# Decoder layer with self-attention, cross-attention, MLP, then gated cross-attention

A Trainium2 kernel in Tile, and a series of changes to it. Each change is traced through the code, then its result is given.

The kernel keeps 16 batches of 128 tokens as four groups of four in `x`. `attend` runs self-attention and cross-attention for each group and, after the MLP, gated cross-attention; matmuls and transposes run on the tensor engine, and the vector, scalar and gpsimd engines do the elementwise work. `mlp` makes 16 steps (four groups by four blocks of 512 hidden units) with seven block products per 512 by 512 product: the hidden products pass through bank `mm0`, while the seven output products of a group stay in `sc`, `pt` and `mm1` over its four steps. Weights arrive by DMA in the six slots of tag `w`, which they share with the transposed tokens `T_C{g}`. Dependencies between accesses to a tile, and the order of first writes within a tag, order the engines.

## The inputs

The reference program's inputs, by name, type and shape:

~~~text
x: float32 [16, 128, 512]
ctx_2048: float32 [16, 128, 512]
mask_1x1xSxS2_fc1: float32 [1, 1, 128, 128]
mask_Bx1xSxS2_ff1: float32 [16, 1, 128, 128]
mask_BxS2_bf1: bool [16, 128]
L0_xattn_ln1_s: float32 [512]
L0_xattn_ln1_b: float32 [512]
L0_xattn_w_qkv: float32 [512, 1536]
L0_xattn_b_qkv: float32 [1536]
L0_xattn_w_ao: float32 [512, 512]
L0_xattn_b_ao: float32 [512]
L0_xattn_ln2_s: float32 [512]
L0_xattn_ln2_b: float32 [512]
L0_xattn_w_q: float32 [512, 512]
L0_xattn_b_q: float32 [512]
L0_xattn_w_kv: float32 [512, 1024]
L0_xattn_b_kv: float32 [1024]
L0_xattn_w_co: float32 [512, 512]
L0_xattn_b_co: float32 [512]
L0_xattn_ln3_s: float32 [512]
L0_xattn_ln3_b: float32 [512]
L0_xattn_w1: float32 [512, 2048]
L0_xattn_b1: float32 [2048]
L0_xattn_w2: float32 [2048, 512]
L0_xattn_b2: float32 [512]
L1_xattn_Wq: float32 [512, 512]
L1_xattn_Wk: float32 [512, 512]
L1_xattn_Wv: float32 [512, 512]
L1_xattn_Wo: float32 [512, 512]
L1_xattn_ln_gamma: float32 [512]
L1_xattn_ln_beta: float32 [512]
L1_xattn_gate: float32 [1]
~~~

## The kernel

This version passes the check below.

~~~python
import math
from collections import deque
from contextlib import ExitStack
import concourse.bass as bass
import concourse.tile as tile
from concourse import mybir
from concourse.masks import make_identity
from concourse._compat import with_exitstack
F32 = mybir.dt.float32
U8 = mybir.dt.uint8
AF = mybir.ActivationFunctionType
ALU = mybir.AluOpType
AX = mybir.AxisListType
P = 128
NB = 16
S = 128
H = 512
NH = 16
HD = 32
KC = H // P
GB = 4
NG = NB // GB
TG = GB * S
NF = 4 * H // P
EPS = 1e-5
SCALE = 1.0 / math.sqrt(HD)
MASKED = 1e30
@with_exitstack
def decoder_then_gated_cross_attention(ctx: ExitStack, tc: tile.TileContext, a: dict, out: bass.AP):
    nc = tc.nc
    cpool = ctx.enter_context(tc.tile_pool(name="const", bufs=1))
    wpool = ctx.enter_context(tc.tile_pool(name="weights", bufs=6))
    work = ctx.enter_context(tc.tile_pool(name="work", bufs=1))
    psum = ctx.enter_context(tc.tile_pool(name="psum", bufs=1, space=bass.MemoryType.PSUM))
    flip = [0]
    def ps(tag, name):
        if tag == "mm":
            flip[0] ^= 1
            tag = f"mm{flip[0]}"
        return psum.tile([P, 512], F32, tag=tag, name=name, bufs={"sc": 4, "pt": 2}.get(tag, 1))
    turn = [0]
    def copy_out(dst, src):
        turn[0] += 1
        if turn[0] % 2:
            nc.scalar.copy(dst, src)
        else:
            nc.vector.tensor_copy(dst, src)
    def load_tokens(ap, g, name, tag, pool, bufs=1):
        t = pool.tile([P, GB, H], F32, tag=tag, name=f"{name}{g}", bufs=bufs)
        nc.sync.dma_start(out=t, in_=ap[g * GB : (g + 1) * GB].rearrange("b s d -> s b d"))
        return t
    def load_weight(ap, r0, c0, name):
        t = wpool.tile([P, KC, H], F32, tag="w", name=name)
        nc.sync.dma_start(out=t, in_=ap[r0 : r0 + H, c0 : c0 + H].rearrange("(k p) n -> p k n", p=P))
        return t
    def load_row(ap, name):
        t = work.tile([P, H], F32, tag="row", name=name, bufs=2)
        nc.sync.dma_start(out=t, in_=ap.partition_broadcast(P))
        return t
    ident = cpool.tile([P, P], F32, tag="ident", name="ident")
    make_identity(nc, ident)
    mhalf = cpool.tile([P, GB], F32, tag="mhalf", name="mhalf")
    nc.gpsimd.memset(mhalf, -0.5)
    x = [load_tokens(a["x"], 0, "x", "x0", cpool)]
    vectors = [
        ("ln1_s", a["L0_xattn_ln1_s"]), ("ln1_b", a["L0_xattn_ln1_b"]), ("b_qk", a["L0_xattn_b_qkv"][0 : 2 * H]),
        ("ln2_s", a["L0_xattn_ln2_s"]), ("ln2_b", a["L0_xattn_ln2_b"]), ("b_q", a["L0_xattn_b_q"]),
        ("b_k", a["L0_xattn_b_kv"][0:H]), ("ln3_s", a["L0_xattn_ln3_s"]), ("ln3_b", a["L0_xattn_ln3_b"]),
        ("b1", a["L0_xattn_b1"]), ("gamma", a["L1_xattn_ln_gamma"]), ("beta", a["L1_xattn_ln_beta"]),
    ]
    nrow = sum(ap.shape[0] for _, ap in vectors) // P
    vrows = cpool.tile([nrow, P], F32, tag="vrows", name="vrows")
    at, row = {}, 0
    for name, ap in vectors:
        n = ap.shape[0] // P
        nc.scalar.dma_start(out=vrows[row : row + n, :], in_=ap.rearrange("(c p) -> c p", p=P))
        at[name] = row
        row += n
    vcols = cpool.tile([P, nrow], F32, tag="vcols", name="vcols")
    tv = ps("mm", "tv")
    nc.tensor.transpose(tv[:, 0:nrow], vrows, ident[0:nrow, 0:nrow])
    nc.vector.tensor_copy(vcols, tv[:, 0:nrow])
    def col(name, c):
        i = at[name] + c
        return vcols[:, i : i + 1]
    w = {}
    w["sq"] = load_weight(a["L0_xattn_w_qkv"], 0, 0, "w_sq")
    w["sk"] = load_weight(a["L0_xattn_w_qkv"], 0, H, "w_sk")
    w["sv"] = load_weight(a["L0_xattn_w_qkv"], 0, 2 * H, "w_sv")
    bv_row = load_row(a["L0_xattn_b_qkv"][2 * H : 3 * H], "bv_row")
    bo_row = load_row(a["L0_xattn_b_ao"], "bao_row")
    ms1 = cpool.tile([P, S], F32, tag="ms1", name="ms1")
    ma1 = cpool.tile([P, S], F32, tag="ma1", name="ma1")
    def mask_terms(ms, ma):
        nc.vector.tensor_scalar(ma, ms, 1.0, -10000.0, ALU.subtract, ALU.mult)
        nc.vector.tensor_scalar(ms, ms, -SCALE, None, ALU.mult)
    nc.scalar.dma_start(out=ms1, in_=a["mask_1x1xSxS2_fc1"][0, 0])
    mask_terms(ms1, ma1)
    mrow8 = cpool.tile([NB, S], U8, tag="mrow8", name="mrow8")
    nc.scalar.dma_start(out=mrow8, in_=a["mask_BxS2_bf1"])
    mrow = cpool.tile([NB, S], F32, tag="mrow", name="mrow")
    nc.vector.tensor_copy(mrow, mrow8)
    some = cpool.tile([NB, 1], F32, tag="some", name="some")
    nc.vector.tensor_reduce(some, mrow, AX.X, ALU.max)
    nc.vector.reciprocal(some, some)
    nc.vector.tensor_scalar(mrow, mrow, some, None, ALU.mult)
    tm = ps("mm", "tm")
    nc.tensor.transpose(tm[:, 0:NB], mrow, ident[0:NB, 0:NB])
    mcol = cpool.tile([P, NB], F32, tag="mcol", name="mcol")
    nc.vector.tensor_copy(mcol, tm[:, 0:NB])
    gate = cpool.tile([P, 1], F32, tag="gate", name="gate")
    nc.scalar.dma_start(out=gate, in_=a["L1_xattn_gate"].partition_broadcast(P))
    nc.scalar.activation(gate, gate, AF.Tanh)
    w["so"] = load_weight(a["L0_xattn_w_ao"], 0, 0, "w_ao")
    for g in range(1, NG):
        x.append(load_tokens(a["x"], g, "x", f"x{g}", cpool))
    def load_enc(g):
        return load_tokens(a["ctx_2048"], g, "enc", "enc", work, bufs=2)
    def normalize(src, dst, name, batches=range(GB)):
        for b in batches:
            mv = work.tile([P, 2], F32, tag="mv", name=f"mv_{name}_{b}", bufs=4)
            st = work.tile([P, 6], F32, tag="st", name=f"st_{name}_{b}", bufs=4)
            nc.vector.bn_stats(st, src[:, b, :])
            nc.vector.bn_aggr(mv, st)
            rstd = work.tile([P, 1], F32, tag="rstd", name=f"rstd_{name}_{b}", bufs=4)
            nc.vector.tensor_scalar(rstd, mv[:, 1:2], EPS, None, ALU.add)
            nc.gpsimd.tensor_tensor(rstd, rstd, mhalf[:, 0:1], ALU.pow)
            nc.vector.tensor_scalar(dst[:, b, :], src[:, b, :], mv[:, 0:1], rstd, ALU.subtract, ALU.mult)
    def ln_tile(name):
        return work.tile([P, GB, H], F32, tag="ln", name=f"ln_{name}")
    def act_tile(name):
        return work.tile([P, KC, TG], F32, tag="actT", name=f"T_{name}")
    def transpose_chunk(t, src, k, name, scale=None, bias=None):
        tp = ps("mm", f"tp_{name}_{k}")
        for b in range(GB):
            nc.tensor.transpose(tp[:, b * S : (b + 1) * S], src[:, b, k * P : (k + 1) * P], ident)
        if scale is None:
            copy_out(t[:, k, :], tp)
        else:
            nc.scalar.activation(t[:, k, :], tp, AF.Identity, bias=col(bias, k), scale=col(scale, k))
    def project_chunk(t, wt, actT, c, name, bias=None, bias0=0):
        mm = ps("mm", f"mm_{name}_{c}")
        for k in range(KC):
            nc.tensor.matmul(mm, wt[:, k, c * P : (c + 1) * P], actT[:, k, :], start=(k == 0), stop=(k == KC - 1))
        if bias is None:
            copy_out(t[:, c, :], mm)
        else:
            nc.scalar.activation(t[:, c, :], mm, AF.Identity, bias=col(bias, bias0 + c))
    def values_chunk(v, wt, actT, b, name, bias_row=None, keep=None):
        mm = ps("mm", f"mm_{name}_{b}")
        for k in range(KC):
            nc.tensor.matmul(mm, actT[:, k, b * S : (b + 1) * S], wt[:, k, :], start=(k == 0), stop=(k == KC - 1))
        if keep is None:
            nc.vector.tensor_tensor(v[:, b, :], mm, bias_row, ALU.add)
        else:
            nc.vector.tensor_scalar(v[:, b, :], mm, keep[:, b : b + 1], None, ALU.mult)
    def qkv_tiles(sec):
        sec.q = work.tile([P, KC, TG], F32, tag="qT", name=f"q_{sec.name}", bufs=2)
        sec.k = work.tile([P, KC, TG], F32, tag="kT", name=f"k_{sec.name}", bufs=2)
        sec.v = work.tile([P, GB, H], F32, tag="v", name=f"v_{sec.name}", bufs=2)
    class Section:
        pass
    class Batch:
        def __init__(self, sec, b):
            self.sec, self.b, self.name = sec, b, f"{sec.name}_{b}"
            self.sc, self.s, self.mn, self.sum, self.pT = {}, {}, {}, {}, {}
    def scores(bt):
        sec, t = bt.sec, slice(bt.b * S, (bt.b + 1) * S)
        for j in range(GB):
            bt.sc[j] = ps("sc", f"sc_{bt.name}_{j}")
        for c in range(KC):
            for j in range(GB):
                r = slice(j * HD, (j + 1) * HD)
                nc.tensor.matmul(
                    bt.sc[j][:, c * S : (c + 1) * S], sec.q[r, c, t], sec.k[r, c, t], start=True, stop=True
                )
    def scale_unit(bt, j):
        s = work.tile([P, KC, S], F32, tag="s", name=f"s_{bt.name}_{j}", bufs=6)
        bt.s[j] = s
        bt.sec.scale_mask(s, bt.sc.pop(j).rearrange("p (c k) -> p c k", k=S), bt.b)
    def exp_unit(bt, j):
        s = bt.s[j]
        mn = work.tile([P, KC], F32, tag="mn", name=f"mn_{bt.name}_{j}", bufs=4)
        sm = work.tile([P, KC], F32, tag="sum", name=f"sum_{bt.name}_{j}", bufs=4)
        nc.vector.tensor_reduce(mn, s, AX.X, ALU.min)
        for c in range(KC):
            nc.scalar.activation(
                s[:, c, :], s[:, c, :], AF.Exp, bias=mn[:, c : c + 1], scale=-1.0, accum_out=sm[:, c : c + 1]
            )
        bt.sum[j] = sm
    def norm_unit(bt, j):
        s, sm = bt.s[j], bt.sum.pop(j)
        nc.vector.reciprocal(sm, sm)
        nc.gpsimd.tensor_tensor(s, s, sm.unsqueeze(2).to_broadcast([P, KC, S]), ALU.mult)
    def turn_unit(bt, j):
        s = bt.s.pop(j)
        tp = ps("pt", f"pt_{bt.name}_{j}")
        for c in range(KC):
            nc.tensor.transpose(tp[:, c * S : (c + 1) * S], s[:, c, :], ident)
        pT = work.tile([P, KC, S], F32, tag="pT", name=f"pT_{bt.name}_{j}", bufs=6)
        copy_out(pT.rearrange("p c q -> p (c q)"), tp)
        bt.pT[j] = pT
    def mix(bt):
        sec, b = bt.sec, bt.b
        av = ps("mm", f"av_{bt.name}")
        for c in range(KC):
            for j in range(GB):
                h = c * GB + j
                nc.tensor.matmul(
                    av[j * HD : (j + 1) * HD, c * S : (c + 1) * S], sec.v[:, b, h * HD : (h + 1) * HD],
                    bt.pT[j][:, c, :], start=True, stop=True,
                )
        mT = work.tile([P, KC, S], F32, tag="mT", name=f"mT_{bt.name}", bufs=2)
        copy_out(mT.rearrange("p c q -> p (c q)"), av)
        bt.mT = mT
    def out_project(bt):
        mm = ps("mm", f"mo_{bt.name}")
        for c in range(KC):
            nc.tensor.matmul(mm, bt.mT[:, c, :], bt.sec.w_o[:, c, :], start=(c == 0), stop=(c == KC - 1))
        bt.sec.finish(mm, bt.b)
    def attend(sections, prepared):
        jobs = deque()
        def fill(n):
            for _ in range(min(n, len(jobs))):
                jobs.popleft()()
        if not prepared:
            sections[0].normalize(range(GB))
            jobs.extend(sections[0].jobs())
            fill(len(jobs))
        scored, turned, mixed = deque(), deque(), deque()
        if len(sections) > 1:
            sections[1].normalize(range(GB))
        for i, sec in enumerate(sections):
            if i + 1 < len(sections):
                jobs.extend(sections[i + 1].jobs())
            total, done = len(jobs), 0
            for b in range(GB):
                bt = Batch(sec, b)
                for m in range(GB):
                    step = b * GB + m
                    if m == 0:
                        scores(bt)
                    if m < 2:
                        scale_unit(bt, 2 * m)
                        scale_unit(bt, 2 * m + 1)
                    sec.add_mask(bt.s[m], b)
                    want = total * (step + 1) // (GB * GB)
                    fill(want - done)
                    done = want
                    if scored:
                        norm_unit(*scored[-1])
                    exp_unit(bt, m)
                    scored.append((bt, m))
                    if len(scored) > 2:
                        turn_unit(*scored.popleft())
                    if m == 2 and turned:
                        mix(turned[0])
                    if m == 3 and turned:
                        out_project(turned.popleft())
                turned.append(bt)
                if b == GB - 1 and i + 2 < len(sections):
                    sections[i + 2].normalize(range(GB))
        norm_unit(*scored[-1])
        while scored:
            turn_unit(*scored.popleft())
        while turned:
            mix(turned[0])
            out_project(turned.popleft())
    def bcast_rows(ap):
        return ap.unsqueeze(1).to_broadcast([P, KC, S])
    def residual(g):
        def finish(mm, b):
            nc.vector.tensor_tensor(x[g][:, b, :], x[g][:, b, :], mm, ALU.add)
        return finish
    def add_row(g, row_):
        for b in range(GB):
            nc.gpsimd.tensor_tensor(x[g][:, b, :], x[g][:, b, :], row_, ALU.add)
    class SelfAttention(Section):
        def __init__(self, g):
            self.g, self.name = g, f"A{g}"
            self.finish = residual(g)
        def normalize(self, batches):
            self.ln = ln_tile(self.name)
            normalize(x[self.g], self.ln, self.name, batches)
            add_row(self.g, bo_row)
        def jobs(self):
            n, ln = self.name, self.ln
            lnT = act_tile(n)
            qkv_tiles(self)
            self.w_o = w["so"]
            out = [lambda k=k: transpose_chunk(lnT, ln, k, n, "ln1_s", "ln1_b") for k in range(KC)]
            out += [lambda c=c: project_chunk(self.q, w["sq"], lnT, c, f"q_{n}", "b_qk", 0) for c in range(KC)]
            out += [lambda c=c: project_chunk(self.k, w["sk"], lnT, c, f"k_{n}", "b_qk", KC) for c in range(KC)]
            out += [lambda b=b: values_chunk(self.v, w["sv"], lnT, b, f"v_{n}", bv_row) for b in range(GB)]
            return out
        def scale_mask(self, s, sc, b):
            nc.vector.tensor_tensor(s, sc, bcast_rows(ms1), ALU.mult)
        def add_mask(self, s, b):
            nc.gpsimd.tensor_tensor(s, s, bcast_rows(ma1), ALU.add)
    class CrossAttention(Section):
        def __init__(self, g):
            self.g, self.name = g, f"B{g}"
            self.finish = residual(g)
        def normalize(self, batches):
            if self.g == 0:
                w["ck"] = load_weight(a["L0_xattn_w_kv"], 0, 0, "w_ck")
                w["cv"] = load_weight(a["L0_xattn_w_kv"], 0, H, "w_cv")
                w["bcv"] = load_row(a["L0_xattn_b_kv"][H : 2 * H], "bcv_row")
                w["bco"] = load_row(a["L0_xattn_b_co"], "bco_row")
            self.enc = load_enc(self.g)
            self.ln = ln_tile(self.name)
            normalize(x[self.g], self.ln, self.name, batches)
            add_row(self.g, w["bco"])
        def jobs(self):
            g, n, ln = self.g, self.name, self.ln
            if g == 0:
                w["cq"] = load_weight(a["L0_xattn_w_q"], 0, 0, "w_cq")
                w["co"] = load_weight(a["L0_xattn_w_co"], 0, 0, "w_co")
            self.ms = work.tile([P, GB, S], F32, tag="ms", name=f"ms_{g}", bufs=2)
            self.ma = work.tile([P, GB, S], F32, tag="ma", name=f"ma_{g}", bufs=2)
            nc.sync.dma_start(
                out=self.ms, in_=a["mask_Bx1xSxS2_ff1"][g * GB : (g + 1) * GB, 0].rearrange("b q k -> q b k")
            )
            mask_terms(self.ms, self.ma)
            encT = act_tile(f"e{g}")
            lnT = []
            qkv_tiles(self)
            self.w_o = w["co"]
            def turn_ln(k):
                if k == 0:
                    lnT.append(act_tile(n))
                transpose_chunk(lnT[0], ln, k, n, "ln2_s", "ln2_b")
            out = [lambda k=k: transpose_chunk(encT, self.enc, k, f"e{g}") for k in range(KC)]
            out += [lambda c=c: project_chunk(self.k, w["ck"], encT, c, f"k_{n}", "b_k", 0) for c in range(KC)]
            out += [lambda b=b: values_chunk(self.v, w["cv"], encT, b, f"v_{n}", w["bcv"]) for b in range(GB)]
            out += [lambda k=k: turn_ln(k) for k in range(KC)]
            out += [lambda c=c: project_chunk(self.q, w["cq"], lnT[0], c, f"q_{n}", "b_q", 0) for c in range(KC)]
            return out
        def scale_mask(self, s, sc, b):
            nc.vector.tensor_tensor(s, sc, bcast_rows(self.ms[:, b, :]), ALU.mult)
        def add_mask(self, s, b):
            nc.gpsimd.tensor_tensor(s, s, bcast_rows(self.ma[:, b, :]), ALU.add)
    HF = TG // 2
    def halves(t):
        return [[t[:, 2 * i : 2 * i + 2, j * HF : (j + 1) * HF] for j in range(2)] for i in range(2)]
    def quarter(pool, tag, name, bufs):
        return pool.tile([P, 2, HF], F32, tag=tag, name=name, bufs=bufs)
    def weight_sums(wt, t, eng):
        (b11, b12), (b21, b22) = halves(wt)
        t2, t3, t4 = (t[:, n] for n in range(3))
        eng.tensor_tensor(t3, b22, b12, ALU.subtract)
        eng.tensor_tensor(b12, b12, b11, ALU.subtract)
        eng.tensor_tensor(t2, b22, b12, ALU.subtract)
        eng.tensor_tensor(t4, t2, b21, ALU.subtract)
        return [b11, b21, b22, t4, b12, t2, t3]
    def token_sums(xt, s3, s2, s4, eng):
        (x11, x21), (x12, x22) = halves(xt)
        eng.tensor_tensor(s3, x11, x21, ALU.subtract)
        eng.tensor_tensor(x21, x21, x22, ALU.add)
        eng.tensor_tensor(s2, x21, x11, ALU.subtract)
        eng.tensor_tensor(s4, x12, s2, ALU.subtract)
        return [x11, x12, s4, x22, x21, s2, s3]
    NI = 4
    steps = [(g, i) for g in range(NG) for i in range(NI)]
    def mlp(after_last):
        b2_row = load_row(a["L0_xattn_b2"], "b2_row")
        db1 = cpool.tile([P, NF], F32, tag="db1", name="db1")
        for i in range(NI):
            c0 = at["b1"] + i * KC
            nc.vector.tensor_tensor(
                db1[:, 2 * i : 2 * i + 2], vcols[:, c0 + 2 : c0 + 4], vcols[:, c0 : c0 + 2], ALU.subtract
            )
        def prepare(g):
            ln = ln_tile(f"C{g}")
            normalize(x[g], ln, f"C{g}")
            add_row(g, b2_row)
            return ln
        def turn(g, ln):
            t = wpool.tile([P, KC, TG], F32, tag="w", name=f"T_C{g}")
            for k in range(KC):
                transpose_chunk(t, ln, k, f"C{g}", "ln3_s", "ln3_b")
            s3, s2, s4 = (quarter(work, "pT", f"sx{n}_{g}", 6) for n in range(3))
            return token_sums(t, s3, s2, s4, nc.gpsimd)
        def load(n):
            g, i = steps[n]
            w1 = load_weight(a["L0_xattn_w1"], 0, i * H, f"w1_{g}_{i}")
            w2 = load_weight(a["L0_xattn_w2"], i * H, 0, f"w2_{g}_{i}")
            t1 = work.tile([P, 3, 2, HF], F32, tag="v", name=f"t1_{n}", bufs=2)
            t2 = work.tile([P, 3, 2, HF], F32, tag="enc", name=f"t2_{n}", bufs=2)
            return weight_sums(w1, t1, nc.vector), weight_sums(w2, t2, nc.vector)
        def hidden_product(n, p, left, right, h):
            g, i = steps[n]
            mm = psum.tile([P, 512], F32, tag="mm0", name=f"h_{n}_{p}", bufs=1)
            for o in range(2):
                for k in range(2):
                    nc.tensor.matmul(
                        mm[:, o * HF : (o + 1) * HF], right[:, k, o * P : (o + 1) * P], left[:, k, :],
                        start=(k == 0), stop=(k == 1),
                    )
            mm = mm.rearrange("p (o t) -> p o t", t=HF)
            (h11, h21), (h12, h22) = halves(h)
            def gelu(block):
                nc.scalar.activation(block, block, AF.Gelu_apprx_tanh)
            if p == 0:
                for o in range(2):
                    nc.scalar.activation(h11[:, o], mm[:, o], AF.Identity, bias=col("b1", i * KC + o))
            elif p == 5:
                nc.vector.tensor_tensor(h12, mm, h11, ALU.add)
            elif p == 1:
                nc.vector.tensor_tensor(h11, mm, h11, ALU.add)
                gelu(h11)
            elif p == 6:
                nc.vector.tensor_tensor(h21, mm, h12, ALU.add)
            elif p == 4:
                for o in range(2):
                    nc.scalar.activation(
                        h22[:, o], mm[:, o], AF.Identity, bias=db1[:, 2 * i + o : 2 * i + o + 1]
                    )
                nc.gpsimd.tensor_tensor(h12, h12, h22, ALU.add)
                nc.gpsimd.tensor_tensor(h22, h22, h21, ALU.add)
                gelu(h22)
            elif p == 3:
                nc.vector.tensor_tensor(h21, h21, mm, ALU.subtract)
                gelu(h21)
            elif p == 2:
                nc.vector.tensor_tensor(h12, mm, h12, ALU.add)
                gelu(h12)
        def out_product(n, p, left, right, acc):
            g, i = steps[n]
            if i == 0:
                tag, bufs = ("sc", 4) if p < 4 else ("pt", 2) if p < 6 else ("mm1", 1)
                acc[p] = psum.tile([P, 512], F32, tag=tag, name=f"o_{g}_{p}", bufs=bufs)
            for b in range(2):
                for k in range(2):
                    nc.tensor.matmul(
                        acc[p][:, b * HF : (b + 1) * HF], left[:, k, b * P : (b + 1) * P], right[:, k, :],
                        start=(i == 0 and b == 0 and k == 0), stop=(i == NI - 1 and k == 1), skip_group_check=True,
                    )
            if i < NI - 1:
                return
            mm = acc[p].rearrange("p (b n) -> p b n", n=HF)
            (x11, x12), (x21, x22) = halves(x[g])
            add, gadd = nc.vector.tensor_tensor, nc.gpsimd.tensor_tensor
            if p == 0:
                acc["m1"] = quarter(work, "s", f"m1_{g}", 6)
                nc.scalar.copy(acc["m1"], mm)
                gadd(x11, x11, acc["m1"], ALU.add)
            elif p == 1:
                add(x11, mm, x11, ALU.add)
            elif p == 3:
                add(x21, x21, mm, ALU.subtract)
            elif p == 5:
                acc["u2"] = quarter(work, "s", f"u2_{g}", 6)
                add(acc["u2"], mm, acc["m1"], ALU.add)
                gadd(x12, x12, acc["u2"], ALU.add)
            elif p == 6:
                acc["u3"] = quarter(work, "s", f"u3_{g}", 6)
                add(acc["u3"], mm, acc["u2"], ALU.add)
                gadd(x21, x21, acc["u3"], ALU.add)
                gadd(x22, x22, acc["u3"], ALU.add)
            elif p == 4:
                m5 = quarter(work, "s", f"m5_{g}", 6)
                nc.scalar.copy(m5, mm)
                gadd(x12, x12, m5, ALU.add)
                gadd(x22, x22, m5, ALU.add)
            elif p == 2:
                add(x12, mm, x12, ALU.add)
        H_ORDER = (0, 5, 1, 6, 4, 3, 2)
        O_ORDER = (0, 1, 3, 5, 6, 4, 2)
        sides = turn(0, prepare(0))
        weights = {0: load(0)}
        before = None
        acc = {}
        for n in range(len(steps) + 1):
            if n + 1 < len(steps):
                weights[n + 1] = load(n + 1)
            if n < len(steps):
                g, i = steps[n]
                if i == 0 and n:
                    sides = following
                h = work.tile([P, KC, TG], F32, tag="qT", name=f"h_{n}", bufs=2)
                if i == 1 and g + 1 < NG:
                    ln = prepare(g + 1)
            for r in range(7):
                if n < len(steps):
                    p = H_ORDER[r]
                    hidden_product(n, p, sides[p], weights[n][0][p], h)
                if before is not None:
                    p = O_ORDER[r]
                    out_product(n - 1, p, before[p], weights[n - 1][1][p], acc)
            if n < len(steps):
                t = work.tile([P, 3, 2, HF], F32, tag="kT", name=f"sh_{n}", bufs=2)
                before = token_sums(h, t[:, 0], t[:, 1], t[:, 2], nc.gpsimd)
                if i == 2 and g + 1 < NG:
                    following = turn(g + 1, ln)
            if n == len(steps) - 1:
                after_last()
            weights.pop(n - 1, None)
    def load_gated_weight(key, ap):
        raw = load_weight(ap, 0, 0, f"raw_{key}")
        t = wpool.tile([P, KC, H], F32, tag="w", name=f"gw_{key}")
        for k in range(KC):
            tp = ps("mm", f"tw_{key}_{k}")
            for c in range(KC):
                nc.tensor.transpose(tp[:, c * P : (c + 1) * P], raw[:, c, k * P : (k + 1) * P], ident)
            copy_out(t[:, k, :], tp)
        w[f"g{key}"] = t
    class GatedAttention(Section):
        def __init__(self, g):
            self.g, self.name = g, f"D{g}"
        def normalize(self, batches):
            self.enc = load_enc(self.g)
            normalize(self.enc, self.enc, self.name, batches)
        def jobs(self):
            g, n = self.g, self.name
            m8 = work.tile([P, GB, S], U8, tag="m8", name=f"m8_{g}", bufs=2)
            nc.sync.dma_start(
                out=m8.rearrange("p b k -> p (b k)"),
                in_=a["mask_BxS2_bf1"][g * GB : (g + 1) * GB].rearrange("b k -> (b k)").partition_broadcast(P),
            )
            self.ma = work.tile([P, GB, S], F32, tag="ma", name=f"gma_{g}", bufs=2)
            nc.vector.tensor_scalar(self.ma, m8, 1.0, -MASKED, ALU.subtract, ALU.mult)
            aT = act_tile(f"a{g}")
            xT = []
            qkv_tiles(self)
            self.w_o = w["go"]
            keep = mcol[:, g * GB : (g + 1) * GB]
            def turn_x(k):
                if k == 0:
                    xT.append(act_tile(n))
                transpose_chunk(xT[0], x[g], k, n)
            out = [lambda k=k: transpose_chunk(aT, self.enc, k, f"a{g}", "gamma", "beta") for k in range(KC)]
            out += [lambda c=c: project_chunk(self.k, w["gk"], aT, c, f"k_{n}") for c in range(KC)]
            out += [lambda b=b: values_chunk(self.v, w["gv"], aT, b, f"v_{n}", keep=keep) for b in range(GB)]
            out += [lambda k=k: turn_x(k) for k in range(KC)]
            out += [lambda c=c: project_chunk(self.q, w["gq"], xT[0], c, f"q_{n}") for c in range(KC)]
            return out
        def scale_mask(self, s, sc, b):
            nc.vector.scalar_tensor_tensor(s, sc, -SCALE, bcast_rows(self.ma[:, b, :]), ALU.mult, ALU.add)
        def add_mask(self, s, b):
            pass
        def finish(self, mm, b):
            xb = x[self.g][:, b, :]
            nc.vector.scalar_tensor_tensor(xb, mm, gate, xb, ALU.mult, ALU.add)
            nc.sync.dma_start(out=out[self.g * GB + b], in_=xb)
    def prepare_gated():
        load_gated_weight("k", a["L1_xattn_Wk"])
    attend([SelfAttention(g) for g in range(NG)] + [CrossAttention(g) for g in range(NG)], False)
    mlp(prepare_gated)
    load_gated_weight("v", a["L1_xattn_Wv"])
    load_gated_weight("q", a["L1_xattn_Wq"])
    load_gated_weight("o", a["L1_xattn_Wo"])
    attend([GatedAttention(g) for g in range(NG)], False)
_INS = [
    "x", "ctx_2048", "mask_1x1xSxS2_fc1", "mask_Bx1xSxS2_ff1", "mask_BxS2_bf1",
    "L0_xattn_ln1_s", "L0_xattn_ln1_b", "L0_xattn_w_qkv", "L0_xattn_b_qkv", "L0_xattn_w_ao", "L0_xattn_b_ao",
    "L0_xattn_ln2_s", "L0_xattn_ln2_b", "L0_xattn_w_q", "L0_xattn_b_q", "L0_xattn_w_kv", "L0_xattn_b_kv",
    "L0_xattn_w_co", "L0_xattn_b_co", "L0_xattn_ln3_s", "L0_xattn_ln3_b", "L0_xattn_w1", "L0_xattn_b1",
    "L0_xattn_w2", "L0_xattn_b2", "L1_xattn_Wq", "L1_xattn_Wk", "L1_xattn_Wv", "L1_xattn_Wo",
    "L1_xattn_ln_gamma", "L1_xattn_ln_beta", "L1_xattn_gate",
]
def kernel(**inputs):
    import numpy as _np
    import concourse.bacc as _bacc
    from concourse.bass_utils import run_bass_kernel_spmd as _run
    nc = _bacc.Bacc("TRN2", target_bir_lowering=False, num_devices=1)
    arrays, args = {}, {}
    for name in _INS:
        arr = _np.ascontiguousarray(inputs[name])
        arrays[f"in_{name}_dram"] = arr
        args[name] = nc.dram_tensor(
            f"in_{name}_dram", arr.shape, mybir.dt.from_np(arr.dtype), kind="ExternalInput"
        ).ap()
    out = nc.dram_tensor("out_0_dram", (NB, S, H), F32, kind="ExternalOutput").ap()
    with tile.TileContext(nc) as tc:
        decoder_then_gated_cross_attention(tc, args, out)
    r = _run(nc, [arrays], core_ids=[0])
    return r.results[0]["out_0_dram"]
~~~

## The check

Each version is built for the chip and then run in the instruction-level simulator with its race detector on. The run must end, and the outputs must be finite and agree with the reference within bounds. A version can fail by a data race (a PSUM bank conflict among them), a semaphore race, a deadlock, NaN or inf, wrong values, a read of memory that it has not written, or a refusal by the build. The simulator fills memory that was never written with NaN and refuses most reads of bytes that still belong to an earlier tile. Tile gives a tile its slot at its first write; tiles of one tag take their slots in the order in which the code first writes them, while other ready work may be reordered; a deadlock over slots is found when the kernel is built.

## Change 1, to the kernel above

~~~diff
--- before.py
+++ after.py
@@ -376,21 +376,23 @@
             add_row(g, b2_row)
             return ln
         def turn(g, ln):
-            t = wpool.tile([P, KC, TG], F32, tag="w", name=f"T_C{g}")
+            t = wpool.tile([P, KC, TG], F32, tag="w", name=f"T_C{g}") if g % 2 else act_tile(f"C{g}")
             for k in range(KC):
                 transpose_chunk(t, ln, k, f"C{g}", "ln3_s", "ln3_b")
             s3, s2, s4 = (quarter(work, "pT", f"sx{n}_{g}", 6) for n in range(3))
             return token_sums(t, s3, s2, s4, nc.gpsimd)
-        def load(n):
+        def load_w1(n):
             g, i = steps[n]
-            w1 = load_weight(a["L0_xattn_w1"], 0, i * H, f"w1_{g}_{i}")
-            w2 = load_weight(a["L0_xattn_w2"], i * H, 0, f"w2_{g}_{i}")
-            t1 = work.tile([P, 3, 2, HF], F32, tag="v", name=f"t1_{n}", bufs=2)
-            t2 = work.tile([P, 3, 2, HF], F32, tag="enc", name=f"t2_{n}", bufs=2)
-            return weight_sums(w1, t1, nc.vector), weight_sums(w2, t2, nc.vector)
+            wt = load_weight(a["L0_xattn_w1"], 0, i * H, f"w1_{g}_{i}")
+            return weight_sums(wt, work.tile([P, 3, 2, HF], F32, tag="v", name=f"t1_{n}", bufs=2), nc.vector)
+        def load_w2(n):
+            g, i = steps[n]
+            wt = load_weight(a["L0_xattn_w2"], i * H, 0, f"w2_{g}_{i}")
+            return weight_sums(wt, work.tile([P, 3, 2, HF], F32, tag="enc", name=f"t2_{n}", bufs=2), nc.vector)
         def hidden_product(n, p, left, right, h):
             g, i = steps[n]
-            mm = psum.tile([P, 512], F32, tag="mm0", name=f"h_{n}_{p}", bufs=1)
+            tag = ("mm0", "mm1", "pt")[H_ORDER.index(p) % 3] if n == 0 else "mm0"
+            mm = psum.tile([P, 512], F32, tag=tag, name=f"h_{n}_{p}", bufs=2 if tag == "pt" else 1)
             for o in range(2):
                 for k in range(2):
                     nc.tensor.matmul(
@@ -468,34 +470,35 @@
         H_ORDER = (0, 5, 1, 6, 4, 3, 2)
         O_ORDER = (0, 1, 3, 5, 6, 4, 2)
         sides = turn(0, prepare(0))
-        weights = {0: load(0)}
+        right1, right2 = {0: load_w1(0)}, {}
         before = None
         acc = {}
         for n in range(len(steps) + 1):
+            if n < len(steps):
+                right2[n] = load_w2(n)
             if n + 1 < len(steps):
-                weights[n + 1] = load(n + 1)
+                right1[n + 1] = load_w1(n + 1)
             if n < len(steps):
                 g, i = steps[n]
                 if i == 0 and n:
                     sides = following
                 h = work.tile([P, KC, TG], F32, tag="qT", name=f"h_{n}", bufs=2)
-                if i == 1 and g + 1 < NG:
+                if i == 0 and g + 1 < NG:
                     ln = prepare(g + 1)
             for r in range(7):
                 if n < len(steps):
                     p = H_ORDER[r]
-                    hidden_product(n, p, sides[p], weights[n][0][p], h)
+                    hidden_product(n, p, sides[p], right1[n][p], h)
                 if before is not None:
                     p = O_ORDER[r]
-                    out_product(n - 1, p, before[p], weights[n - 1][1][p], acc)
+                    out_product(n - 1, p, before[p], right2[n - 1][p], acc)
             if n < len(steps):
                 t = work.tile([P, 3, 2, HF], F32, tag="kT", name=f"sh_{n}", bufs=2)
                 before = token_sums(h, t[:, 0], t[:, 1], t[:, 2], nc.gpsimd)
-                if i == 2 and g + 1 < NG:
+                if i == 1 and g + 1 < NG:
                     following = turn(g + 1, ln)
             if n == len(steps) - 1:
                 after_last()
-            weights.pop(n - 1, None)
     def load_gated_weight(key, ap):
         raw = load_weight(ap, 0, 0, f"raw_{key}")
         t = wpool.tile([P, KC, H], F32, tag="w", name=f"gw_{key}")
~~~

The change splits `load` into `load_w1` and `load_w2`, puts even groups' `T_C` in tag `actT`, rotates PSUM tags at step 0, and moves `prepare` and `turn` one step earlier. Two things are to be checked: whether the `mm1` transposes in `turn` can get their bank around `acc[6]`, and whether weights written after `T_C` in tag `w` get slots before `out_product` needs them.

Calls of `ps("mm", …)` alternate and begin with `mm1`. Before `turn(1, ln)` their number is even: two in the setup, 24 per self-attention section, 28 per cross-attention section, four in `turn(0, …)`. So chunk 0 of `T_C1` goes to `mm1`, which has one bank. Group 0's `acc[6]` is first written there by `out_product(0, 6, …)` at `n == 1` and is read out only after `out_product(3, 6, …)` at `n == 4`. `turn(1, ln)` now stands at the end of `n == 1`, so chunk 0 waits for the products of steps 1 to 3.

`T_C1` is odd and stays in tag `w`. The code order there is `w2_0_1`, `w1_0_2`, `T_C1`, `w2_0_2`, `w1_0_3`, `w2_0_3`. The code's first write of `T_C1` is chunk 0's activation, so the last three loads come behind it. `out_product(2, 6, …)` needs `w2_0_2`, and step 3 needs the other two.

The circle closes: chunk 0 waits for `mm1`, `acc[6]` for those loads, the loads for chunk 0. `ln_C1` keeps the only `ln` slot meanwhile.

Verdict: it deadlocks.

Result: the version deadlocked.

~~~text
DeadlockException: Deadlock detected!
Tile gma_2_8086 (needed by I-8087, InstTensorScalarPtr from kernel.py::525) is waiting for a slot of tag 'ma' of pool 'work' (bufs=2); all of that tag's slots are held by gma_0_7330, gma_1_7493.
Tile mv_C3_0_6263 (needed by I-6266, InstBNStatsAggregate from kernel.py::124) is waiting for a slot of tag 'mv' of pool 'work' (bufs=4); all of that tag's slots are held by mv_C2_0_5778, mv_C2_1_5786, mv_C2_2_5794, mv_C2_3_5802.
Tile ln_C2_5777 (needed by I-5785, InstTensorScalarPtr from kernel.py::128) is waiting for a slot of tag 'ln' of pool 'work' (bufs=1); all of that tag's slots are held by ln_C1_5337.
Tile tp_C1_0_5535 (needed by I-5536, InstMatmult from kernel.py::136) is waiting for a slot of tag 'mm1' of pool 'psum' (bufs=1); all of that tag's slots are held by o_0_6_5500.
[cut]
~~~

## Change 2, to the kernel above

~~~diff
--- before.py
+++ after.py
@@ -130,8 +130,8 @@
         return work.tile([P, GB, H], F32, tag="ln", name=f"ln_{name}")
     def act_tile(name):
         return work.tile([P, KC, TG], F32, tag="actT", name=f"T_{name}")
-    def transpose_chunk(t, src, k, name, scale=None, bias=None):
-        tp = ps("mm", f"tp_{name}_{k}")
+    def transpose_chunk(t, src, k, name, scale=None, bias=None, bank="mm"):
+        tp = ps(bank, f"tp_{name}_{k}")
         for b in range(GB):
             nc.tensor.transpose(tp[:, b * S : (b + 1) * S], src[:, b, k * P : (k + 1) * P], ident)
         if scale is None:
@@ -375,22 +375,25 @@
             normalize(x[g], ln, f"C{g}")
             add_row(g, b2_row)
             return ln
-        def turn(g, ln):
-            t = wpool.tile([P, KC, TG], F32, tag="w", name=f"T_C{g}")
-            for k in range(KC):
-                transpose_chunk(t, ln, k, f"C{g}", "ln3_s", "ln3_b")
+        def turned_tile(g):
+            return wpool.tile([P, KC, TG], F32, tag="w", name=f"T_C{g}") if g % 2 else act_tile(f"C{g}")
+        def turn(g, t, ln, k):
+            transpose_chunk(t, ln, k, f"C{g}", "ln3_s", "ln3_b", "mm0" if g else "mm")
+        def sums_of(g, t):
             s3, s2, s4 = (quarter(work, "pT", f"sx{n}_{g}", 6) for n in range(3))
             return token_sums(t, s3, s2, s4, nc.gpsimd)
-        def load(n):
+        def load_w1(n):
             g, i = steps[n]
-            w1 = load_weight(a["L0_xattn_w1"], 0, i * H, f"w1_{g}_{i}")
-            w2 = load_weight(a["L0_xattn_w2"], i * H, 0, f"w2_{g}_{i}")
-            t1 = work.tile([P, 3, 2, HF], F32, tag="v", name=f"t1_{n}", bufs=2)
-            t2 = work.tile([P, 3, 2, HF], F32, tag="enc", name=f"t2_{n}", bufs=2)
-            return weight_sums(w1, t1, nc.vector), weight_sums(w2, t2, nc.vector)
+            wt = load_weight(a["L0_xattn_w1"], 0, i * H, f"w1_{g}_{i}")
+            return weight_sums(wt, work.tile([P, 3, 2, HF], F32, tag="v", name=f"t1_{n}", bufs=2), nc.vector)
+        def load_w2(n):
+            g, i = steps[n]
+            wt = load_weight(a["L0_xattn_w2"], i * H, 0, f"w2_{g}_{i}")
+            return weight_sums(wt, work.tile([P, 3, 2, HF], F32, tag="enc", name=f"t2_{n}", bufs=2), nc.vector)
         def hidden_product(n, p, left, right, h):
             g, i = steps[n]
-            mm = psum.tile([P, 512], F32, tag="mm0", name=f"h_{n}_{p}", bufs=1)
+            tag = ("mm0", "mm1", "pt")[H_ORDER.index(p) % 3] if n == 0 else "mm0"
+            mm = psum.tile([P, 512], F32, tag=tag, name=f"h_{n}_{p}", bufs=2 if tag == "pt" else 1)
             for o in range(2):
                 for k in range(2):
                     nc.tensor.matmul(
@@ -467,13 +470,19 @@
                 add(x12, mm, x12, ALU.add)
         H_ORDER = (0, 5, 1, 6, 4, 3, 2)
         O_ORDER = (0, 1, 3, 5, 6, 4, 2)
-        sides = turn(0, prepare(0))
-        weights = {0: load(0)}
+        ln = prepare(0)
+        lnT = turned_tile(0)
+        for k in range(KC):
+            turn(0, lnT, ln, k)
+        sides = sums_of(0, lnT)
+        right1, right2 = {0: load_w1(0)}, {}
         before = None
         acc = {}
         for n in range(len(steps) + 1):
+            if n < len(steps):
+                right2[n] = load_w2(n)
             if n + 1 < len(steps):
-                weights[n + 1] = load(n + 1)
+                right1[n + 1] = load_w1(n + 1)
             if n < len(steps):
                 g, i = steps[n]
                 if i == 0 and n:
@@ -481,21 +490,23 @@
                 h = work.tile([P, KC, TG], F32, tag="qT", name=f"h_{n}", bufs=2)
                 if i == 1 and g + 1 < NG:
                     ln = prepare(g + 1)
+                lnT = turned_tile(g + 1) if i == 2 and g + 1 < NG else None
             for r in range(7):
                 if n < len(steps):
                     p = H_ORDER[r]
-                    hidden_product(n, p, sides[p], weights[n][0][p], h)
+                    hidden_product(n, p, sides[p], right1[n][p], h)
                 if before is not None:
                     p = O_ORDER[r]
-                    out_product(n - 1, p, before[p], weights[n - 1][1][p], acc)
+                    out_product(n - 1, p, before[p], right2[n - 1][p], acc)
+                if n < len(steps) and lnT is not None and r < KC:
+                    turn(g + 1, lnT, ln, r)
             if n < len(steps):
                 t = work.tile([P, 3, 2, HF], F32, tag="kT", name=f"sh_{n}", bufs=2)
                 before = token_sums(h, t[:, 0], t[:, 1], t[:, 2], nc.gpsimd)
-                if i == 2 and g + 1 < NG:
-                    following = turn(g + 1, ln)
+                if lnT is not None:
+                    following = sums_of(g + 1, lnT)
             if n == len(steps) - 1:
                 after_last()
-            weights.pop(n - 1, None)
     def load_gated_weight(key, ap):
         raw = load_weight(ap, 0, 0, f"raw_{key}")
         t = wpool.tile([P, KC, H], F32, tag="w", name=f"gw_{key}")
~~~

The change splits the weight loads, alternates `T_C` between tags `w` and `actT`, rotates PSUM tags at step 0, and interleaves `turn` chunks in `mm0` with the products of step `i == 2`. Two things are to be checked: whether each `mm0` tile is released before the next in code order needs the bank, and whether `T_C` and the weights fit the six `w` slots in write order.

From `n == 1` on, all hidden products use `mm0`, and `"mm0" if g else "mm"` sends the chunks of groups 1 to 3 there too. At `i == 2` of groups 0 to 2 that makes eleven tiles in one bank. A hidden tile is read out by the scalar or vector engine within its own call, into `h`; the two `qT` slots need only `out_product(n - 2, …)`, one step back. A chunk is read out by its activation into `lnT`. No such reader waits for anything that comes later in the code, so the bank returns each time. `mm1` and `pt` serve hidden products only at `n == 0`, before `acc` is written.

In tag `w`, six loads from `w1_0_0` to `w2_0_2` fill the slots, and `w1_0_3` follows `w1_0_0`. `T_C1` then needs the slot of `w1_0_1` or `w2_0_0`, both last read at `n == 1`. While it lives, a step uses four weights (`w2` of `n - 1` and `n`, `w1` of `n` and `n + 1`): five of six slots. `T_C3` counts alike. `T_C0` is last read at `n == 3`, and `T_C2` is first written at `n == 6`, so `actT` suffices.

Verdict: it passes the check.

Result: the version passed the check.

## Change 3, to the kernel above

~~~diff
--- before.py
+++ after.py
@@ -376,7 +376,7 @@
             add_row(g, b2_row)
             return ln
         def turn(g, ln):
-            t = wpool.tile([P, KC, TG], F32, tag="w", name=f"T_C{g}")
+            t = wpool.tile([P, KC, TG], F32, tag="w", name=f"T_C{g}") if g % 2 else act_tile(f"C{g}")
             for k in range(KC):
                 transpose_chunk(t, ln, k, f"C{g}", "ln3_s", "ln3_b")
             s3, s2, s4 = (quarter(work, "pT", f"sx{n}_{g}", 6) for n in range(3))
~~~

The change allocates the `T_C` tile of even groups with `act_tile`, in tag `actT`, and leaves odd groups' tiles in tag `w`. Two things are to be checked: whether the single `actT` slot is free of its earlier tile's readers when each even `T_C` is first written, and whether the remaining tiles of tag `w` still get their six slots in write order.

Tag `actT` has one slot. The tile before `T_C0` is `T_B3`, last read by the `q_B3` projections, which precede `mlp` and wait for nothing in it. `T_C0` is read by the hidden products of steps 0 to 3. `turn(2, ln)` writes `T_C2` from the end of `n == 6`, and step 11 reads it last; the gated section's `T_a0` comes after that. Each tile finds the slot free.

In tag `w`, `load(3)` at the top of `n == 2` puts `w1_0_3` and `w2_0_3` ahead of `T_C1`; `w1_1_0` and `w2_1_0` come behind. Chunk 0 of `T_C1` needs `mm1`, held by `acc[6]` until `out_product(3, 6, …)`. That product waits for the two loads ahead and the step 3 hidden block, whose bank `mm0` is free once chunks 1 and 3, which need no `mm1`, are copied out. The loads behind serve group 1, which needs `T_C1` anyway.

A step uses `w2` of `n - 1` and both weights of `n` and `n + 1`: five, and six with `T_C1` or `T_C3`. No weight is queued behind `T_C2`.

Verdict: it passes the check.

Result: the version passed the check.

## Change 4, on top of change 2

~~~diff
--- before.py
+++ after.py
@@ -498,8 +498,6 @@
                 if before is not None:
                     p = O_ORDER[r]
                     out_product(n - 1, p, before[p], right2[n - 1][p], acc)
-                if n < len(steps) and lnT is not None and r < KC:
-                    turn(g + 1, lnT, ln, r)
             if n < len(steps):
                 t = work.tile([P, 3, 2, HF], F32, tag="kT", name=f"sh_{n}", bufs=2)
                 before = token_sums(h, t[:, 0], t[:, 1], t[:, 2], nc.gpsimd)
~~~

The change removes the `turn(g + 1, lnT, ln, r)` call from the product loop, leaving `turned_tile` and `sums_of` in place. Two things are to be checked: whether every element of `lnT` that `sums_of(g + 1, lnT)` reads has been written, and whether the `ln` tile from `prepare(g + 1)` reaches the `sides` that the next group's `hidden_product` calls use.

At `n == 2`, `turned_tile(1)` names `T_C1` in tag `w`. In the version it starts from, the four `turn(g + 1, lnT, ln, r)` calls were the only lines that filled it. Now `sums_of(1, lnT)` is the first use of the tile, and `token_sums` begins with `eng.tensor_tensor(s3, x11, x21, ALU.subtract)`. The only write into the tile is the in-place `x21` add, which itself reads `x21` and `x22` first. Not one element that the first of these lines reads has been written.

The bytes are not fresh either. Six loads, `w1_0_0` to `w2_0_2`, fill the tag, and `w1_0_3` takes the slot of `w1_0_0`. The slots open next are those of `w1_0_1`, last read by the hidden products of step 1, and `w2_0_0`, last read by `out_product` of step 0. So `T_C1` covers bytes that still belong to an earlier weight tile, and the simulator refuses the read.

The second place fails too: nothing reads the `ln` of `prepare(g + 1)`, so group 1's `sides` would hold old weights in place of tokens. `sides` first changes at `n == 4`; the refused read stands at the end of `n == 2` and is met first.

Verdict: it reads memory that it has not written, or goes out of bounds.

Result: the version read memory that it had not written, or went out of bounds.

~~~text
RuntimeError: Attempt to read data for sbuf tensor T_C1_5549 (id: 780) accessed memory that's potentially conflicting with
  - w1_0_1_5329 (line 53, id: 752)
~~~

## Change 5, on top of change 2

~~~diff
--- before.py
+++ after.py
@@ -490,7 +490,6 @@
                 h = work.tile([P, KC, TG], F32, tag="qT", name=f"h_{n}", bufs=2)
                 if i == 1 and g + 1 < NG:
                     ln = prepare(g + 1)
-                lnT = turned_tile(g + 1) if i == 2 and g + 1 < NG else None
             for r in range(7):
                 if n < len(steps):
                     p = H_ORDER[r]
~~~

The change removes the per-step assignment that set `lnT` to `turned_tile(g + 1)` at `i == 2` and to `None` otherwise. Two things are to be checked: whether the `turn` calls write a tile that the current `sides` no longer need, and whether the `following` built by `sums_of` for group `g + 1` comes from that group's normalized tokens.

`lnT` is set once, to `turned_tile(0)`, before the step loop. Without the per-step line it stays `T_C0` and is never `None`, so `turn(g + 1, lnT, ln, r)` runs for `r` 0 to 3 in every step and writes the tile that `sides` names. At `n == 0`, `ln` is still `ln_C0`, so chunks 0 and 1 get group 0's plain tokens back. But `token_sums` had stored `x21 + x22` in `x21`, which is `sides[4]`, and `H_ORDER` uses it at `r == 4`, after the rewrite. That product is wrong already. From `n == 1`, `ln` is `ln_C1`: at `r == 4` and `r == 5` group 0 reads group 1's tokens, and from `n == 2` also at `r == 0` and `r == 2`.

`following` is rebuilt at the end of every step, and `sides` takes the one from `i == 3`. That one comes from the `ln` prepared at `i == 1`, so group `g + 1` starts with its own tokens.

Its first step rewrites `x21` again, in group 3 as well. Code order is kept between the accesses, so the values are finite and free of races, but the output is wrong.

Verdict: it gives wrong values.

Result: the version gave wrong values.

~~~text
output 0 (16, 128, 512): relative error 3.672e-01 (under 2e-2 is asked for); farthest at (10, 15, 415): -2.957763433456421 for -0.6053963303565979
~~~
